# A change to a kernel

A Trainium2 kernel in raw Bass. Each change is traced through the code before it is run; then its result is given, and at the end why.

## The inputs

The reference program's inputs, by name, type and shape:

~~~text
L0_attn_x: float32 [4, 512, 256]
L0_attn_wq_codes: float32 [256, 2048]
L0_attn_wq_scales: float32 [8, 2048]
L0_attn_bq: float32 [2048]
L0_attn_wk_codes: float32 [256, 2048]
L0_attn_wk_scales: float32 [8, 2048]
L0_attn_bk: float32 [2048]
L0_attn_wv_codes: float32 [256, 2048]
L0_attn_wv_scales: float32 [8, 2048]
L0_attn_bv: float32 [2048]
L0_attn_wo_codes: float32 [2048, 256]
L0_attn_wo_scales: float32 [64, 256]
L0_attn_bo: float32 [256]
L0_ffn_W: float32 [256, 256]
L0_ffn_gate_w: float32 [8, 256]
L0_ffn_A: float32 [8, 16, 256]
L0_ffn_B: float32 [8, 256, 16]
L0_c: float32 [4, 256]
L0_wmod: float32 [256, 1536]
~~~

## The kernel

This version passes the check below. Parts that the changes do not touch are left out, as marked.

~~~python
import concourse.bass as bass
from concourse import mybir
from contextlib import ExitStack
def kernel_body(
    nc: bass.Bass,
    x: bass.AP,
    wq_codes: bass.AP,
    wq_scales: bass.AP,
    bq: bass.AP,
    wk_codes: bass.AP,
    wk_scales: bass.AP,
    bk: bass.AP,
    wv_codes: bass.AP,
    wv_scales: bass.AP,
    bv: bass.AP,
    wo_codes: bass.AP,
    wo_scales: bass.AP,
    bo: bass.AP,
    ffn_w: bass.AP,
    gate_w: bass.AP,
    lora_a: bass.AP,
    lora_b: bass.AP,
# ... lines 23 to 25 left out
):
    f32 = mybir.dt.float32
    f32r = mybir.dt.float32r
    ALU = mybir.AluOpType
    ACT = mybir.ActivationFunctionType
    AX = mybir.AxisListType
    B, S, D = x.shape
    FEAT = wq_codes.shape[1]
    HD = 128
    P = 128
    PAIRS = FEAT // (2 * HD)
    PW = 2 * HD
    DC = D // P
    QT = S // P
    BLK = D // wq_scales.shape[0]
    NB = P // BLK
    SPB = 2
    SPP = SPB * B
    EXP, RANK = lora_a.shape[0], lora_a.shape[1]
    ER = EXP * RANK
    O = ffn_w.shape[0]
    LORA_ALPHA = 16.0
    EPS = 1e-5
    MODS = wmod.shape[1] // P
    SA, CA, GA, SB, CB, GB = (DC * i for i in range(6))
    NT = B * QT
    SCORE_SCALE = float(HD) ** -0.5
    assert D == 256 and S == 512 and ER == P and B == 4
    with ExitStack() as ctx:
        def sb(name, shape, dt=f32):
            return ctx.enter_context(nc.sbuf_tensor(name, shape, dt))
        def sem(name):
            return ctx.enter_context(nc.semaphore(name))
        ident = sb("ident", [P, P])
        x_nat = sb("x_nat", [P, NT, D])
        hT_hi = sb("hT_hi", [P, DC, B * S], f32r)
        hT_lo = sb("hT_lo", [P, DC, B * S], f32r)
        hT32 = sb("hT32", [P, 2, S])
# ... lines 64 to 66 left out
        w_hi = {m: sb(f"w{m}_hi", [P, 2, PW], f32r) for m in "qkvo"}
        w_lo = {m: sb(f"w{m}_lo", [P, 2, PW], f32r) for m in "qkvo"}
        stage = sb("stage", [P, 8, 2 * PW])
        def staged(i):
            return {m: stage[:, i + 2 * "qkvo".index(m)].rearrange("p (c n) -> p c n", c=2) for m in "qkvo"}
        codes, scales = staged(0), staged(1)
        w32 = scales
# ... lines 74 to 79 left out
        G = P // 32
# ... lines 81 to 94 left out
        NH = FEAT // P
        VECS = 3 * NH
        c_raw = sb("c_raw", [B * DC, P])
        vec_raw = sb("vec_raw", [VECS, P])
        vecT = sb("vecT", [P, VECS])
        bias = vecT[:, 0:3 * NH].rearrange("p (n h) -> p n h", n=3)
        bias_now = sb("bias_now", [P, 2, 2])
# ... lines 102 to 133 left out
        GROUPS = ((0, 1, 2), (3,))
        GT = 3 * QT
# ... lines 136 to 142 left out
        def bank(name):
            return ctx.enter_context(nc.psum_tensor(name, [P, S], f32))
        score_ps = [bank(f"score{i}") for i in range(QT)]
        qv_ps, ky_ps = bank("qv"), bank("ky")
        o_ps = [bank("o"), bank("y")]
# ... lines 148 to 151 left out
        ident_0, ident_ok, iota_ok, half_ok = (sem(n) for n in ("ident_0", "ident_ok", "iota_ok", "half_ok"))
        ld_c, c_tr, ld_vec, vec_tr, vec_ok, ld_wmod, ld_wmod2, ld_ffn = (
            sem(n) for n in ("ld_c", "c_tr", "ld_vec", "vec_tr", "vec_ok", "ld_wmod", "ld_wmod2", "ld_ffn"))
        ld_x_first, ld_b = sem("ld_x_first"), sem("ld_b")
        ld_x = [sem(f"ld_x{b}") for b in range(B)]
        ld_w = {m: sem(f"ld_w{m}") for m in "qkvo"}
        ld_w_first = {m: sem(f"ld_w{m}_first") for m in "qkvo"}
        c_exped, silu_step, mod_mm, mod_ok = (sem(n) for n in ("c_exped", "silu_step", "mod_mm", "mod_ok"))
        mod2_mm, guard_step, guard_ok, gate_tr, gate_ev, gate_kept, ld_ga, ld_gb = (
            sem(n) for n in ("mod2_mm", "guard_step", "guard_ok", "gate_tr", "gate_ev", "gate_kept", "ld_ga", "ld_gb"))
        bo_mm, bo_ok, bv_zero, ld_bo, bv_ok, ga_bo_ok = (sem(n) for n in ("bo_mm", "bo_ok", "bv_zero", "ld_bo", "bv_ok", "ga_bo_ok"))
        zb_ok, shift_ok, zin_ok, hb_hi = sem("zb_ok"), sem("shift_ok"), sem("zin_ok"), sem("hb_hi")
        end_tr, end_hi_ok, p_lo_dve = sem("end_tr"), sem("end_hi_ok"), sem("p_lo_dve")
# ... lines 165 to 167 left out
        bias_ok = sem("bias_ok")
        ffn_tr, ffn_ev = sem("ffn_tr"), sem("ffn_ev")
        ln_step, ln_var, ln_rstd, z_ok = (sem(n) for n in ("ln_step", "ln_var", "ln_rstd", "z_ok"))
        h_tr, h_ev, h_hi, h_lo = (sem(n) for n in ("h_tr", "h_ev", "h_hi", "h_lo"))
        w_prod = {m: sem(f"w{m}_prod") for m in "qkvo"}
        wq_scaled = sem("wq_scaled")
        w_hi_ok = {m: sem(f"w{m}_hi_ok") for m in "qkvo"}
        w_ok = {m: sem(f"w{m}_ok") for m in "qkvo"}
# ... lines 176 to 188 left out
        gate_dram = nc.dram_tensor("gate_rows", (B, 2, D), f32, kind="Internal").ap()
        mod_cols = wmod.rearrange("(c p) n -> p c n", p=P)
        CODES = dict(q=wq_codes, k=wk_codes, v=wv_codes, o=wo_codes)
        SCALES = dict(q=wq_scales, k=wk_scales, v=wv_scales, o=wo_scales)
        LDW = 16 * 3
        LDW_FIRST = 16 * 5
        INPUT_AT = {1: 2, 3: 3}
        INPUT_BANKS = {0: score_ps[2:4], 1: o_ps, 2: o_ps, 3: (o_ps[0], ky_ps)}
        def batch_of(s):
            return (s % SPP) // SPB
        def tokens(b):
            return slice(b * S, (b + 1) * S)
        def ag_view(u):
            return (qv_ps, ky_ps)[u][:, 0:2 * (ER + EXP)].rearrange("p (t n) -> p t n", t=2)
        def hwT_bank(b):
            return qv_ps
        MOVED = 16 * G * G
        def landed(p, s):
            return MOVED * (SPP // 2) * p + MOVED * (s // 2 + 1)
        def flat(v):
            return v.rearrange("p i k q -> p (i k q)")
        def turned(par, kt):
            return pT32[:, par, :, :, kt, :].rearrange("p a i q -> p i a q")
        def load_weights(queue, m, p):
            if m == "o":
                rows = CODES[m].rearrange("(h p) d -> p h d", p=P)
                queue.dma_start(codes[m][:, :, :], rows[:, bass.ds(2 * p, 2), :]).then_inc(ld_w[m], 16)
                for j in range(2):
                    start = 2 * NB * D * p + j * NB * D
                    src = bass.AP(SCALES[m].tensor, start, [[D, NB], [0, BLK], [1, D]])
                    queue.dma_start(scales[m][:, j], src).then_inc(ld_w[m], 16)
                return
            cols = CODES[m].rearrange("(c p) f -> p c f", p=P)
            queue.dma_start(codes[m][:, :, :], cols[:, :, bass.ds(PW * p, PW)]).then_inc(ld_w[m], 16)
            for c in range(DC):
                start = PW * p + c * NB * FEAT
                src = bass.AP(SCALES[m].tensor, start, [[FEAT, NB], [0, BLK], [1, PW]])
                queue.dma_start(scales[m][:, c], src).then_inc(ld_w[m], 16)
        def load_first(queue, m):
            if m == "o":
                rows = CODES[m].rearrange("(h p) d -> p h d", p=P)[:, 0:2]
                at, row, half = [BLK * a for a in range(NB)], D, NB * D
            else:
                rows = CODES[m].rearrange("(c p) f -> p c f", p=P)[:, :, 0:PW]
                at, row, half = [BLK * a for a in range(NB)], FEAT, NB * FEAT
            queue.dma_start(codes[m][:, :, :], rows).then_inc(ld_w_first[m], 16)
            for a in range(NB):
                src = bass.AP(SCALES[m].tensor, a * row, [[0, BLK], [half, 2], [1, PW]])
                queue.dma_start(scales[m][at[a]:at[a] + BLK], src).then_inc(ld_w_first[m], 16)
        def split(t, kt):
            return t[:, kt].rearrange("p (i a q) -> p i a q", i=QT, a=G)
        block = ctx.enter_context(nc.Block())
        @block.sync
        def _(sp):
            sp.dma_start(c_raw[:, :], cond.rearrange("b (c p) -> (b c) p", p=P)).then_inc(ld_c, 16)
            first = x[0].rearrange("(p t) d -> p t d", p=P)
            sp.dma_start(x_nat[:, 0:2], first[:, 0:2]).then_inc(ld_x_first, 16)
            sp.dma_start(x_nat[:, 2:QT], first[:, 2:QT]).then_inc(ld_x[0], 16)
            sp.dma_start(wmod_1, mod_cols[:, :, 0:GA * P]).then_inc(ld_wmod, 16)
            def load_x(b):
                sp.dma_start(x_nat[:, b * QT:(b + 1) * QT], x[b].rearrange("(p t) d -> p t d", p=P)).then_inc(ld_x[b], 16)
            load_first(sp, "q")
            load_first(sp, "k")
            load_x(1)
            load_first(sp, "v")
            load_x(2)
            load_first(sp, "o")
            load_x(3)
            sp.dma_start(wmod_2, mod_cols[:, :, GA * P:MODS * P]).then_inc(ld_wmod2, 16)
            def pair(p, first=False, last=False):
                for s in range(SPP - 1 if last else SPP):
                    n = SPP * p + s
                    par = s % 2
                    sp.wait_ge(pB_ok, QT * (n + 1))
                    for a in range(G):
                        for g in range(G):
                            sp.dma_start(flat(pT32[32 * g:32 * (g + 1), par, a]),
                                         flat(pB[32 * a:32 * (a + 1), par, g])).then_inc(p_land[par], 16)
# ... lines 267 to 270 left out
            for i in range(2 * B):
                sp.wait_ge(res_ok, i + 1)
                rows = out[i // 2].rearrange("(p t) d -> p t d", p=P)
                sp.dma_start(rows[:, 2 * (i % 2):2 * (i % 2) + 2], x_nat[:, 2 * i:2 * i + 2]).then_inc(stored, 16)
            sp.wait_ge(stored, 16 * 2 * B)
        @block.gpsimd
        def _(pool):
# ... lines 278 to 288 left out
            def inverse_std(i):
                pool.wait_ge(ln_var, i + 1)
                if 0 < i < 2 * B - 1:
                    pool.tensor_tensor(mv[:, i % B, :, 0], mv[:, i % B, :, 0], minus_one[:, :].to_broadcast([P, QT]),
                                       ALU.mult).then_inc(neg_ok, 1)
                pool.tensor_tensor(rstd[:, i % B], var_eps[:, i % B], minus_half[:, :].to_broadcast([P, QT]),
                                   ALU.pow).then_inc(ln_rstd, 1)
                if 0 < i < 2 * B - 1:
                    pool.wait_ge(ln_rstd, i + 1)
                    pool.wait_ge(neg_ok, i)
                    pool.tensor_tensor(shift[:, i % B], rstd[:, i % B], mv[:, i % B, :, 0], ALU.mult).then_inc(shift_ok, 1)
            def product(m, p):
                if isinstance(p, int) and p == 0:
                    pool.wait_ge(ld_w_first[m], LDW_FIRST)
                else:
                    pool.wait_ge(ld_w[m], LDW * p)
                if m == "q":
                    pool.wait_ge(wq_scaled, p)
                pool.tensor_tensor(w32[m][:, :, :], codes[m][:, :, :], scales[m][:, :, :], ALU.mult).then_inc(w_prod[m], 1)
            def parts(m, p, j):
                if m == "v":
                    cut, done = (slice(None), slice(None), slice(None)), p
                elif m == "o":
                    cut, done = (slice(None), j, slice(None)), 2 * p + j
                else:
                    cut, done = (slice(None), slice(None), slice(j * HD, (j + 1) * HD)), 2 * p + j
                pool.wait_ge(w_prod[m], p + 1)
                pool.tensor_tensor(w_hi[m][cut], w32[m][cut], one[:, 0:1].to_broadcast([P, PW]) if m == "o" else ones[:, 0:1].to_broadcast([P, 2, HD if m in "qk" else PW]), ALU.mult).then_inc(w_hi_ok[m], 1)
                pool.wait_ge(w_hi_ok[m], done + 1)
                pool.tensor_tensor(w_lo[m][cut], w32[m][cut], w_hi[m][cut].bitcast(f32), ALU.subtract).then_inc(w_ok[m], 1)
            def input_lo(b):
                for c in range(DC):
                    if b < 2:
                        pool.wait_ge(h_hi, DC * b + c + 1)
                    else:
                        pool.wait_ge(hb_hi, DC * (b - 2) + c + 1)
                    pool.tensor_tensor(hT_lo[:, c, tokens(b)], hT32[:, c], hT_hi[:, c, tokens(b)].bitcast(f32),
                                       ALU.subtract).then_inc(h_lo, 1)
            def v_low(count, par, half):
                pool.wait_ge(v_hi_ok, count)
                pool.wait_ge(v_ok, count)
                pool.tensor_tensor(v_lo[:, par, 2 * half:2 * half + 2], v32[:, half],
                                   v_hi[:, par, 2 * half:2 * half + 2].bitcast(f32), ALU.subtract).then_inc(v_lo_ok, 1)
            def prob_low(n, par, kts=range(QT)):
                for kt in kts:
                    pool.wait_ge(p_hi_ok, QT * n + kt + 1)
                    pool.tensor_tensor(split(pT_lo, kt), turned(par, kt), split(pT_hi, kt).bitcast(f32),
                                       ALU.subtract).then_inc(p_lo_ok, 1)
            inverse_std(0)
            parts("q", 0, 0)
            product("k", 0)
            parts("k", 0, 0)
            parts("q", 0, 1)
            inverse_std(1)
            product("v", 0)
            parts("v", 0, 0)
            parts("k", 0, 1)
            v_low(1, 0, 0)
            def gate(b):
                pool.wait_ge(y_ok, QT * (SPP * (PAIRS - 1) + SPB * (b + 1)))
                pool.wait_ge(ld_ga, 16)
                pool.tensor_tensor(y_acc[:, b * QT:(b + 1) * QT], y_acc[:, b * QT:(b + 1) * QT],
                                   ga_row[:, b:b + 1].to_broadcast([P, QT, D]), ALU.mult).then_inc(yg_ok[b], 1)
            def add_gated_bo(b):
                pool.wait_ge(ld_ga, 16)
                pool.wait_ge(bo_ok, 1)
                if b >= 2:
                    pool.wait_ge(xb_ok[b - 2], 1)
                pool.tensor_tensor(ga_bo[:, b % 2], ga_row[:, b], bo_row[:, :], ALU.mult).then_inc(ga_bo_ok, 1)
                pool.wait_ge(ga_bo_ok, b + 1)
                pool.tensor_tensor(x_nat[:, b * QT:(b + 1) * QT], x_nat[:, b * QT:(b + 1) * QT],
                                   ga_bo[:, b % 2:b % 2 + 1].to_broadcast([P, QT, D]), ALU.add).then_inc(xb_ok[b], 1)
            def times_gb(b):
                pool.wait_ge(ffn_ev, 2)
                pool.wait_ge(ld_gb, 16)
                pool.tensor_tensor(w_gb[b], wT[:, :, :], gb_row[:, b:b + 1].to_broadcast([P, DC, O]), ALU.mult).then_inc(wg_ok[b], 1)
                pool.tensor_tensor(b_gb[b], bT[:, :], gb_row[:, b], ALU.mult).then_inc(wg_ok[b], 1)
            def pair(p, first=False, last=False):
                for s in range(SPP):
# ... lines 368 to 427 left out
            N = SPP * PAIRS
            def weighted_rows(b):
                g = (0, 0, 0, 1)[b]
                pool.wait_ge(wmat_ok, g + 1)
                rows = lora[b].rearrange("p t (e r) -> p (t e) r", e=EXP)
                weights = wmat[:, b * QT:(b + 1) * QT].rearrange("p t e -> p (t e)")
                pool.tensor_tensor(rows, rows, weights.unsqueeze(2).to_broadcast([P, QT * EXP, RANK]), ALU.mult).then_inc(hw_ok, 1)
# ... lines 435 to 438 left out
            rows = slice(2 * QT, 3 * QT)
            pool.tensor_tensor(x_nat[:, rows], y_acc[:, rows], x_nat[:, rows], ALU.add).then_inc(x1_ok, 1)
            inverse_std(B + 2)
            inverse_std(B + 3)
# ... lines 443 to 445 left out
        def _(act):
            for i, vec in enumerate((bq, bk, bv)):
                act.dma_start(vec_raw[i * NH:(i + 1) * NH, :], vec.rearrange("(h p) -> h p", p=P)).then_inc(ld_vec, 16)
            act.wait_ge(bv_zero, 1)
            act.dma_start(bv_wo[0:1], bo.rearrange("(o d) -> o d", o=1)).then_inc(ld_bo, 16)
            act.wait_ge(c_tr, 1)
            act.activation(c_exp[:, :], o_ps[0][:, 0:B * DC], ACT.Exp, scale=-1.0).then_inc(c_exped, 1)
            def scale_codes(p):
                act.wait_ge(ld_w["q"], LDW * p)
                act.wait_ge(w_prod["q"], p)
                act.activation(codes["q"][:, :, :], codes["q"][:, :, :], ACT.Copy, scale=SCORE_SCALE).then_inc(wq_scaled, 1)
            act.wait_ge(mod_mm, 1)
            act.activation(modT[:, SA:SA + DC], ky_ps[:, 0:DC * B].rearrange("p (j b) -> p j b", b=B), ACT.Copy).then_inc(mod_ok, 1)
            act.activation(modT[:, CA:CA + DC], ky_ps[:, DC * B:2 * DC * B].rearrange("p (j b) -> p j b", b=B), ACT.Copy,
                           bias=1.0).then_inc(mod_ok, 1)
            act.wait_ge(mod_ok, 2)
            def input_high(b, c, bank):
                act.wait_ge(h_tr, DC * b + c + 1)
                if b:
                    act.wait_ge(h_lo, DC * (b - 1) + c + 1)
                act.activation(hT32[:, c], bank[:, :], ACT.Identity, bias=modT[:, SA + c, b:b + 1],
                               scale=modT[:, CA + c, b:b + 1]).then_inc(h_ev, 1)
            for c in range(DC):
                input_high(0, c, score_ps[2 + c])
            act.wait_ge(vec_ok, 2)
            act.activation(bias_now[:, 0:2], bias[:, 0:2, 0:2], ACT.Copy).then_inc(bias_ok, 1)
            act.wait_ge(bias_ok, 1)
            def q_high(count, j):
                act.wait_ge(q_mm, count)
                act.activation(q_hi[:, :], qv_ps[:, :], ACT.Identity, bias=bias_now[:, 0, j:j + 1]).then_inc(q_hi_ok, 1)
            def k_high(count, j):
                act.wait_ge(k_mm, count)
                act.activation(k_hi[:, :], ky_ps[:, :], ACT.Identity, bias=bias_now[:, 1, j:j + 1]).then_inc(k_hi_ok, 1)
            def v_out(count, par, half, bank=qv_ps):
                act.wait_ge(v_mm, count)
                ps = bank[:, :].rearrange("p (t f) -> p t f", t=2)
                act.activation(v_hi[:, par, 2 * half:2 * half + 2, :], ps, ACT.Copy).then_inc(v_hi_ok, 1)
                if not (isinstance(count, int) and count <= 2):
                    act.wait_ge(v_lo_ok, count - 2)
                act.activation(v32[:, half], ps, ACT.Copy).then_inc(v_ok, 1)
            def o_high(count, bank=o_ps[0]):
                act.wait_ge(o_mm, count)
                act.activation(o_hi[:, :], bank[:, :], ACT.Copy).then_inc(o_hi_ok, 1)
            def prob_high(par, have, to=pT_hi):
                act.wait_ge(p_land[par], have)
                for kt in range(QT):
                    act.activation(split(to, kt), turned(par, kt), ACT.Copy).then_inc(p_hi_ok, 1)
            def mod_columns(first, count):
                return o_ps[1][:, first * B:(first + count) * B].rearrange("p (j b) -> p j b", b=B)
            def normalise(b, tiles):
                act.wait_ge(shift_ok, b)
                if b >= 2:
                    act.wait_ge(h_tr, DC * (b - 1))
                for t in tiles:
                    act.activation(z[:, b % 2, t], x_nat[:, b * QT + t], ACT.Identity, bias=shift[:, b, t:t + 1],
                                   scale=rstd[:, b, t:t + 1]).then_inc(zin_ok, 1)
            def input_cast(b, c):
                act.wait_ge(h_ev, DC * b + c + 1)
                act.activation(hT_hi[:, c, tokens(b)], hT32[:, c], ACT.Copy).then_inc(hb_hi, 1)
            def ffn_normalise(b):
                act.wait_ge(shift_ok, B + b)
                for t in range(QT):
                    act.activation(z_2[:, t] if b == 2 else z[:, b % 2, t], x_nat[:, b * QT + t], ACT.Identity, bias=shift[:, b, t:t + 1],
                                   scale=rstd[:, b, t:t + 1]).then_inc(zb_ok, 1)
            def ffn_input_out(b, c, bank):
                act.wait_ge(z2_tr, DC * b + (c + 1 if b else DC))
                act.activation(h2T[b][:, c], bank[:, :], ACT.Identity, bias=modT[:, SB + c, b:b + 1],
                               scale=modT[:, CB + c, b:b + 1]).then_inc(z2_ev, 1)
            def lora_out(b):
                if b == 0:
                    act.wait_ge(v_lo_ok, SPP * PAIRS)
                for u in range(2):
                    act.wait_ge(ag_mm, 2 * b + u + 1)
                    t = b * QT + 2 * u
                    act.activation(lora[b][:, 2 * u:2 * u + 2], ag_view(u)[:, :, 0:ER], ACT.Copy).then_inc(ag_ev, 1)
                    act.activation(logit[:, t:t + 2], ag_view(u)[:, :, ER:ER + EXP], ACT.Copy).then_inc(ag_ev, 1)
# ... lines 522 to 633 left out
            N = SPP * PAIRS
            def odds(g):
                act.wait_ge(margin_ok, g + 1)
                gt = QT * len(GROUPS[g])
                act.activation(top[:, 4, 0:gt], top[:, 3, 0:gt], ACT.Exp).then_inc(e2_ok, 1)
            def weighted_lora_out(b):
                act.wait_ge(hw_tr, b + 1)
                act.activation(hwT[b], hwT_bank(b)[:, :], ACT.Copy).then_inc(hwT_ok, 1)
            def ffn_input_high(b):
                for c in range(DC):
                    ffn_input_out(b, c, (qv_ps, ky_ps)[c])
# ... lines 645 to 664 left out
        def _(dve):
# ... lines 666 to 672 left out
            def link(ins):
                steps[0] += 1
                ins.then_inc(ln_step, 1)
                dve.wait_ge(ln_step, steps[0])
            def row_statistics(b, t):
                dve.bn_stats(stats[:, b, t], x_nat[:, b * QT + t]).then_inc(ln_step, 1)
                steps[0] += 1
            def variances(b):
                dve.wait_ge(ln_step, steps[0])
                for t in range(QT):
                    dve.bn_aggr(mv[:, b, t], stats[:, b, t]).then_inc(ln_step, 1)
                steps[0] += QT
                dve.wait_ge(ln_step, steps[0])
                dve.tensor_scalar(var_eps[:, b], mv[:, b, :, 1], EPS, None, ALU.add).then_inc(ln_var, 1)
            def statistics(b):
                for t in range(QT):
                    row_statistics(b, t)
                variances(b)
            def normalise(i):
                b = i % B
                dve.wait_ge(ln_rstd, i + 1)
                for t in range(QT):
                    dve.scalar_tensor_tensor(out=z[:, b % 2, t], in0=x_nat[:, b * QT + t], scalar=mv[:, b, t, 0:1],
                                             in1=rstd[:, b, t:t + 1].to_broadcast([P, D]), op0=ALU.subtract,
                                             op1=ALU.mult).then_inc(z_ok, 1)
            def input_hi(b, c):
                dve.wait_ge(h_ev, DC * b + c + 1)
                dve.tensor_copy(hT_hi[:, c, tokens(b)], hT32[:, c]).then_inc(h_hi, 1)
            def input_lo(b, c):
                dve.wait_ge(h_hi, DC * b + c + 1)
                dve.tensor_tensor(hT_lo[:, c, tokens(b)], hT32[:, c], hT_hi[:, c, tokens(b)].bitcast(f32),
                                  ALU.subtract).then_inc(h_lo, 1)
            def magnitude_guard(part):
                v = modT[:, :, :].rearrange("p (t k) b -> p t k b", t=2)[:, :, GA:GA + DC]
                tmp = [guard[:, i] for i in range(2)]
                if part == 0:
                    dve.wait_ge(mod_ok, 5)
                    dve.tensor_scalar(tmp[0], v, -1.0, None, ALU.mult).then_inc(guard_step, 1)
                elif part == 1:
                    dve.wait_ge(guard_step, 1)
                    dve.scalar_tensor_tensor(out=tmp[0], in0=tmp[0], scalar=0.25, in1=v, op0=ALU.max, op1=ALU.max).then_inc(guard_step, 1)
                elif part == 2:
                    dve.tensor_scalar(tmp[1], v, 0.0, 2.0, ALU.is_ge, ALU.mult).then_inc(guard_step, 1)
                else:
                    dve.wait_ge(guard_step, 3)
                    dve.scalar_tensor_tensor(out=v, in0=tmp[1], scalar=-1.0, in1=tmp[0], op0=ALU.add,
                                             op1=ALU.mult).then_inc(guard_ok, 1)
            for t in range(QT):
                if t % 2 == 0:
                    dve.wait_ge((ld_x_first, ld_x[0])[t // 2], 16)
                row_statistics(0, t)
            variances(0)
            normalise(0)
            dve.wait_ge(ld_w_first["q"], LDW_FIRST)
            dve.scalar_tensor_tensor(out=w32["q"][:, :, :], in0=codes["q"][:, :, :], scalar=SCORE_SCALE, in1=scales["q"][:, :, :],
                                     op0=ALU.mult, op1=ALU.mult).then_inc(w_prod["q"], 1)
            for c in range(DC):
                input_hi(0, c)
                input_lo(0, c)
            dve.wait_ge(vec_tr, 1)
            dve.tensor_copy(vecT[:, NH:VECS], o_ps[1][:, NH:VECS]).then_inc(vec_ok, 1)
            dve.tensor_scalar(vecT[:, 0:NH], o_ps[1][:, 0:NH], SCORE_SCALE, None, ALU.mult).then_inc(vec_ok, 1)
            dve.wait_ge(vec_ok, 2)
            dve.wait_ge(ld_x[1], 16)
            statistics(1)
            def q_low(count, head):
                dve.wait_ge(q_hi_ok, count)
                dve.scalar_tensor_tensor(out=q_lo[:, :], in0=qv_ps[:, :], scalar=bias[:, 0, head], in1=q_hi[:, :].bitcast(f32),
                                         op0=ALU.add, op1=ALU.subtract).then_inc(q_ok, 1)
            def k_low(count, head):
                dve.wait_ge(k_hi_ok, count)
                dve.scalar_tensor_tensor(out=k_lo[:, :], in0=ky_ps[:, :], scalar=bias[:, 1, head], in1=k_hi[:, :].bitcast(f32),
                                         op0=ALU.add, op1=ALU.subtract).then_inc(k_ok, 1)
            def o_low(count, bank=o_ps[0]):
                dve.wait_ge(o_hi_ok, count)
                dve.tensor_tensor(o_lo[:, :], bank[:, :], o_hi[:, :].bitcast(f32), ALU.subtract).then_inc(o_ok, 1)
            def bv_through_wo(p, heads=range(2)):
                dve.wait_ge(w_prod["o"], p + 1)
                for j in heads:
                    bv_j = bias[:, 2, bass.ds(2 * p + j, 1)]
                    if isinstance(p, int) and p == 0 and j == 0:
                        dve.wait_ge(ld_bo, 16)
                    else:
                        dve.wait_ge(bv_ok, 2 * p + j)
                    dve.scalar_tensor_tensor(out=bv_wo, in0=w32["o"][:, j], scalar=bv_j, in1=bv_wo,
                                             op0=ALU.mult, op1=ALU.add).then_inc(bv_ok, 1)
            def y_view(t, banks):
                return banks[t // 2][:, (t % 2) * D:(t % 2 + 1) * D]
            def y_add(n, b, ring, fresh, banks=y_ps):
                dve.wait_ge(inv_ok, n + 1)
                for t in range(QT):
                    if t % 2 == 0:
                        dve.wait_ge(y_mm, DC * n + t // 2 + 1)
                    rows = y_acc[:, b * QT + t]
                    if fresh:
                        dve.tensor_scalar(rows, y_view(t, banks), inv_sum[:, ring, t:t + 1], None, ALU.mult).then_inc(y_ok, 1)
                    else:
                        dve.scalar_tensor_tensor(out=rows, in0=y_view(t, banks), scalar=inv_sum[:, ring, t:t + 1], in1=rows,
                                                 op0=ALU.mult, op1=ALU.add).then_inc(y_ok, 1)
            q_low(1, slice(0, 1))
            k_low(1, slice(0, 1))
            def head_slice(p, s):
                if s < 0:
                    h = 2 * p + s
                elif s >= SPP:
                    h = 2 * p + 2
                else:
                    h = 2 * p + s % 2
                return bass.ds(h, 1)
            def gate(b):
                dve.wait_ge(ld_ga, 16)
                dve.wait_ge(y_ok, QT * (SPP * (PAIRS - 1) + SPB * (b + 1)))
                dve.tensor_tensor(y_acc[:, b * QT:(b + 1) * QT], y_acc[:, b * QT:(b + 1) * QT],
                                  ga_row[:, b:b + 1].to_broadcast([P, QT, D]), ALU.mult).then_inc(yg_ok[b], 1)
            def attended(b):
                dve.wait_ge(yg_ok[b], 1)
                dve.wait_ge(xb_ok[b], 1)
                rows = slice(b * QT, (b + 1) * QT)
                dve.tensor_tensor(x_nat[:, rows], y_acc[:, rows], x_nat[:, rows], ALU.add).then_inc(x1_ok, 1)
                dve.wait_ge(x1_ok, b + 1)
            def prob_low(n, par, kts):
                for kt in kts:
                    dve.wait_ge(p_hi_ok, QT * n + kt + 1)
                    dve.tensor_tensor(split(end_lo[:, 0], kt), turned(par, kt), split(end_hi[:, 0], kt).bitcast(f32),
                                      ALU.subtract).then_inc(p_lo_dve, 1)
# ... lines 798 to 802 left out
                    def maximum(i):
                        dve.wait_ge(s_mm, QT * n + i + 1)
                        dve.tensor_reduce(neg_max[:, i:i + 1], score_ps[i][:, :], AX.X, ALU.max,
                                          negate=True).then_inc(max_ok, 1)
                    def inverse():
                        dve.wait_ge(exp_ok, QT * (n + 1))
                        dve.reciprocal(inv_sum[:, s % 4], row_sum[:, s % 2]).then_inc(inv_ok, 1)
                    def turn(i):
                        dve.wait_ge(exp_ok, QT * n + i + 1)
                        if i == 0 and not early:
                            dve.wait_ge(p_land[s % 2], landed(p, s - 2))
                        if i == QT - 1 and not early:
                            dve.wait_ge(p_lo_ok, QT * (n - 1))
                        dve.transpose(pB[:, s % 2, :, i].rearrange("p g k q -> p k g q"),
                                      prob[:, i].rearrange("p (k g q) -> p k g q", k=QT, g=G)).then_inc(pB_ok, 1)
# ... lines 818 to 871 left out
            N = SPP * PAIRS
            chained = [0]
            def chain(ins):
                chained[0] += 1
                ins.then_inc(router_step, 1)
                dve.wait_ge(router_step, chained[0])
            def wide(v):
                return v.unsqueeze(2).to_broadcast([P, v.shape[1], EXP])
# ... lines 880 to 884 left out
                def row(i):
                    return top[:, i, 0:gt]
                def first_greatest(src, most, hot):
                    chain(dve.tensor_reduce(most, src, AX.X, ALU.max))
                    chain(dve.tensor_tensor(cand_, src, wide(most), ALU.is_equal))
                    chain(dve.scalar_tensor_tensor(out=cand_, in0=cand_, scalar=-float(EXP), in1=iota_,
                                                   op0=ALU.mult, op1=ALU.add))
                    chain(dve.tensor_reduce(row(7), cand_, AX.X, ALU.min))
                    chain(dve.tensor_tensor(hot, cand_, wide(row(7)), ALU.is_equal))
# ... lines 894 to 908 left out
            def residual(b):
                for i in range(2 * b, 2 * b + 2):
                    dve.wait_ge(f_mm, i + 1)
                    dve.tensor_tensor(x_nat[:, 2 * i:2 * i + 2], f_banks[i][:, :].rearrange("p (t d) -> p t d", t=2),
                                      x_nat[:, 2 * i:2 * i + 2], ALU.add).then_inc(res_ok, 1)
            dve.wait_ge(iota_ok, EXP)
            dve.wait_ge(v_lo_ok, N)
            def end_low(kt):
                dve.wait_ge(end_hi_ok, kt + 1)
                dve.tensor_tensor(end_lo[:, 1, kt], end_ps[kt][:, :], end_hi[:, 1, kt].bitcast(f32), ALU.subtract).then_inc(p_lo_dve, 1)
# ... lines 919 to 937 left out
        def _(pe):
            def three(dst, a, b_, first, last):
                (a_hi, a_lo), (b_hi, b_lo) = a, b_
                pe.matmul(dst, a_hi, b_hi, start=first, stop=False)
                pe.matmul(dst, a_hi, b_lo, start=False, stop=False)
                return pe.matmul(dst, a_lo, b_hi, start=False, stop=last)
            pe.wait_ge(ident_ok, 1)
            pe.wait_ge(ld_c, 16)
            pe.transpose(o_ps[0][:, 0:B * DC], c_raw[:, :], ident[0:B * DC, 0:B * DC]).then_inc(c_tr, 1)
            for i in range(20):
                pe.transpose(score_ps[0][:, (i % QT) * P:(i % QT + 1) * P], ident[:, :], ident[:, :])
            pe.wait_ge(ld_wmod, 16)
            pe.wait_ge(silu_ok, 1)
            silu = c_silu[:, :].rearrange("p (b c) -> p c b", c=DC)
            for j in range(SA, GA):
                for c in range(DC):
                    ins = pe.matmul(ky_ps[:, j * B:(j + 1) * B], wmod_1[:, c, j * P:(j + 1) * P], silu[:, c],
                                    start=(c == 0), stop=(c == DC - 1))
            ins.then_inc(mod_mm, 1)
            def transpose_input(b):
                if b == 0:
                    pe.wait_ge(z_ok, QT)
                else:
                    pe.wait_ge(zin_ok, QT * b)
                banks = INPUT_BANKS[b]
                for c in range(DC):
                    for t in range(QT):
                        ins = pe.transpose(banks[c][:, t * P:(t + 1) * P], z[:, b % 2, t, c * P:(c + 1) * P], ident[:, :])
                    ins.then_inc(h_tr, 1)
            transpose_input(0)
            pe.wait_ge(ld_vec, 16 * 3)
            pe.transpose(o_ps[1][:, 0:VECS], vec_raw[:, :], ident[0:VECS, 0:VECS]).then_inc(vec_tr, 1)
            for i in range(14):
                pe.transpose(score_ps[0][:, (i % QT) * P:(i % QT + 1) * P], ident[:, :], ident[:, :])
            def project(dst, m, j, b, by_half=False):
                for c in range(DC):
                    if by_half:
                        pe.wait_ge(h_lo, c + 1)
                    cut = (slice(None), c, slice(j * HD, (j + 1) * HD))
                    ins = three(dst[:, :], (w_hi[m][cut], w_lo[m][cut]),
                                (hT_hi[:, c, tokens(b)], hT_lo[:, c, tokens(b)]), c == 0, c == DC - 1)
                return ins
            def project_v(b, half, bank=qv_ps, tiles=range(2)):
                for t in tiles:
                    first = b * S + (2 * half + t) * P
                    for c in range(DC):
                        cut = (slice(None), c, slice(first, first + P))
                        ins = three(bank[:, t * PW:(t + 1) * PW], (hT_hi[cut], hT_lo[cut]),
                                    (w_hi["v"][:, c], w_lo["v"][:, c]), c == 0, c == DC - 1)
                return ins
            pe.wait_ge(w_ok["q"], 1)
            project(qv_ps, "q", 0, 0, True).then_inc(q_mm, 1)
            pe.wait_ge(w_ok["k"], 1)
            pe.wait_ge(mod_ok, 2)
            project(ky_ps, "k", 0, 0).then_inc(k_mm, 1)
            for i in range(10):
                pe.transpose(score_ps[0][:, (i % QT) * P:(i % QT + 1) * P], ident[:, :], ident[:, :])
            def weighted(n, vpar, j):
                for kt in range(QT):
                    pe.wait_ge(p_lo_ok, QT * n + kt + 1)
                    cut = (slice(None), vpar, kt, slice(j * HD, (j + 1) * HD))
                    ins = three(o_ps[0][:, :], (v_hi[cut], v_lo[cut]), (pT_hi[:, kt], pT_lo[:, kt]), kt == 0, kt == QT - 1)
                ins.then_inc(o_mm, 1)
            def weighted_end(j, bank):
                for kt in range(QT):
                    pe.wait_ge(p_lo_dve, QT * j + kt + 1)
                    cut = (slice(None), (B - 1) % 2, kt, slice(j * HD, (j + 1) * HD))
                    ins = three(bank[:, :], (v_hi[cut], v_lo[cut]), (end_hi[:, j, kt], end_lo[:, j, kt]), kt == 0, kt == QT - 1)
                ins.then_inc(o_mm, 1)
            def end_transposes():
                pe.wait_ge(exp_ok, QT * SPP * PAIRS)
                pe.wait_ge(ag_ev, QT)
                for kt in range(QT):
                    for i in range(QT):
                        ins = pe.transpose(end_ps[kt][:, i * P:(i + 1) * P], prob[:, i, kt * P:(kt + 1) * P], ident[:, :])
                    ins.then_inc(end_tr, 1)
            def out_project(t, j, banks=y_ps):
                cut = (slice(None), slice(t * P, (t + 1) * P))
                ins = three(banks[t // 2][:, (t % 2) * D:(t % 2 + 1) * D], (o_hi[cut], o_lo[cut]),
                            (w_hi["o"][:, j], w_lo["o"][:, j]), True, True)
                if t % 2:
                    ins.then_inc(y_mm, 1)
            def modulation_columns(part):
                for j in range(2 * part, 2 * part + 2):
                    for c in range(DC):
                        ins = pe.matmul(o_ps[1][:, j * B:(j + 1) * B], wmod_2[:, c, j * P:(j + 1) * P], silu[:, c],
                                        start=(c == 0), stop=(c == DC - 1))
                return ins
            def gate_rows(bank):
                for i, m in enumerate((GA, GA + 1, GB, GB + 1)):
                    ins = pe.transpose(bank[0:B, i * P:(i + 1) * P], modT[:, m, :], ident[:, :])
                return ins
            def bo_everywhere():
                pe.wait_ge(bv_ok, 2 * PAIRS)
                pe.matmul(ky_ps[:, 0:D], one[:, 0:1].to_broadcast([P, P]), bv_wo, start=True, stop=True).then_inc(bo_mm, 1)
            def ffn_dense_weights():
                pe.wait_ge(ld_ffn, 16 * 3)
                for c in range(DC):
                    for r in range(O // P):
                        ins = pe.transpose(ky_ps[:, c * O + r * P:c * O + (r + 1) * P], w_raw[:, r, c * P:(c + 1) * P], ident[:, :])
                ins.then_inc(ffn_tr, 1)
            def ffn_router_weights():
                for c in range(DC):
                    at = c * (ER + EXP)
                    pe.transpose(ky_ps[:, at:at + ER], a_raw[:, c * P:(c + 1) * P], ident[:, :])
                    ins = pe.transpose(ky_ps[:, at + ER:at + ER + EXP], g_raw[:, c * P:(c + 1) * P], ident[0:EXP, 0:EXP])
                ins.then_inc(ffn_tr, 1)
            def ffn_lora_weights():
                pe.wait_ge(ld_b, 16 * (O // P))
                for r in range(O // P):
                    ins = pe.transpose(o_ps[0][:, r * P:(r + 1) * P], b_raw[:, r].rearrange("p e r -> p (e r)"), ident[:, :])
                ins.then_inc(ffn_tr, 1)
# ... lines 1050 to 1062 left out
            def lora_rows(b):
                pe.wait_ge(z2_ev, DC * (b + 1))
                for t in range(QT):
                    for c in range(DC):
                        ins = pe.matmul(ag_view(t // 2)[:, t % 2], h2T[b][:, c, t * P:(t + 1) * P], agT[:, c],
                                        start=(c == 0), stop=(c == DC - 1))
                    if t % 2:
                        ins.then_inc(ag_mm, 1)
            def f_tile(b, k):
                return f_banks[2 * b + k // 2][:, (k % 2) * D:(k % 2 + 1) * D]
            def dense(b, half):
                pe.wait_ge(wg_ok[b], 2)
                for k in range(2 * half, 2 * half + 2):
                    for c in range(DC):
                        ins = pe.matmul(f_tile(b, k), h2T[b][:, c, k * P:(k + 1) * P], w_gb[b][:, c],
                                        start=(c == 0 and k % 2 == 0), stop=False)
                ins.then_inc(dense_mm, 1)
            def lora_transpose(b):
                pe.wait_ge(hw_ok, b + 1)
                if b:
                    pe.wait_ge(hwT_ok, b)
                for t in range(QT):
                    ins = pe.transpose(hwT_bank(b)[:, t * P:(t + 1) * P], lora[b][:, t], ident[:, :])
                ins.then_inc(hw_tr, 1)
            def lora_add(b):
                pe.wait_ge(hwT_ok, b + 1)
                for k in range(QT):
                    ins = pe.matmul(f_tile(b, k), hwT[b][:, k * P:(k + 1) * P], b_gb[b], start=False, stop=(k % 2 == 1))
                    if k % 2:
                        ins.then_inc(f_mm, 1)
# ... lines 1093 to 1205 left out
            N = SPP * PAIRS
# ... lines 1207 to 1242 left out
_INS = ["L0_attn_x", "L0_attn_wq_codes", "L0_attn_wq_scales", "L0_attn_bq", "L0_attn_wk_codes", "L0_attn_wk_scales",
        "L0_attn_bk", "L0_attn_wv_codes", "L0_attn_wv_scales", "L0_attn_bv", "L0_attn_wo_codes", "L0_attn_wo_scales",
        "L0_attn_bo", "L0_ffn_W", "L0_ffn_gate_w", "L0_ffn_A", "L0_ffn_B", "L0_c", "L0_wmod"]
_OUTS = [((4, 512, 256), "float32")]
def kernel(**inputs):
# ... lines 1248 to 1253 left out
    for name in _INS:
        a = _np.ascontiguousarray(inputs[name])
        arrays[f"in_{name}_dram"] = a
        args.append(nc.dram_tensor(f"in_{name}_dram", a.shape, _mybir.dt.from_np(a.dtype), kind="ExternalInput").ap())
    for i, (shape, dtype) in enumerate(_OUTS):
        dt = _mybir.dt.from_np(_np.dtype(dtype))
        args.append(nc.dram_tensor(f"out_{i}_dram", shape, dt, kind="ExternalOutput").ap())
# ... lines 1261 to 1265 left out
~~~

## The check

Each version is built for the chip and then run in the instruction-level simulator with its race detector on. The run must end, and the outputs must be finite and agree with the reference within bounds. A version can fail by a data race, a semaphore race, a deadlock, NaN or inf, wrong values, a read of memory that it has not written, or a refusal by the build. The simulator fills memory that was never written with NaN and refuses most reads of bytes that still belong to an earlier tile.

## Change 1, to the kernel above

~~~diff
--- before.py
+++ after.py
@@ -155,7 +155,9 @@
         ld_x_first, ld_b = sem("ld_x_first"), sem("ld_b")
         ld_x = [sem(f"ld_x{b}") for b in range(B)]
         ld_w = {m: sem(f"ld_w{m}") for m in "qkvo"}
-        ld_w_first = {m: sem(f"ld_w{m}_first") for m in "qkvo"}
+        ld_w_first = {m: sem(f"ld_w{m}_first") for m in "vo"}
+        ld_head = {m: sem(f"ld_head_{m}") for m in "qk"}
+        w_half, h0_hi = {m: sem(f"w{m}_half") for m in "qk"}, sem("h0_hi")
         c_exped, silu_step, mod_mm, mod_ok = (sem(n) for n in ("c_exped", "silu_step", "mod_mm", "mod_ok"))
         mod2_mm, guard_step, guard_ok, gate_tr, gate_ev, gate_kept, ld_ga, ld_gb = (
             sem(n) for n in ("mod2_mm", "guard_step", "guard_ok", "gate_tr", "gate_ev", "gate_kept", "ld_ga", "ld_gb"))
@@ -226,15 +228,21 @@
                 queue.dma_start(scales[m][:, c], src).then_inc(ld_w[m], 16)
         def load_first(queue, m):
             if m == "o":
-                rows = CODES[m].rearrange("(h p) d -> p h d", p=P)[:, 0:2]
-                at, row, half = [BLK * a for a in range(NB)], D, NB * D
+                rows, row, half = CODES[m].rearrange("(h p) d -> p h d", p=P)[:, 0:2], D, NB * D
             else:
-                rows = CODES[m].rearrange("(c p) f -> p c f", p=P)[:, :, 0:PW]
-                at, row, half = [BLK * a for a in range(NB)], FEAT, NB * FEAT
+                rows, row, half = CODES[m].rearrange("(c p) f -> p c f", p=P)[:, :, 0:PW], FEAT, NB * FEAT
             queue.dma_start(codes[m][:, :, :], rows).then_inc(ld_w_first[m], 16)
             for a in range(NB):
                 src = bass.AP(SCALES[m].tensor, a * row, [[0, BLK], [half, 2], [1, PW]])
-                queue.dma_start(scales[m][at[a]:at[a] + BLK], src).then_inc(ld_w_first[m], 16)
+                queue.dma_start(scales[m][BLK * a:BLK * (a + 1)], src).then_inc(ld_w_first[m], 16)
+        def load_head(queue, m, j):
+            cols = slice(j * HD, (j + 1) * HD)
+            queue.dma_start(codes[m][:, :, cols], CODES[m].rearrange("(c p) f -> p c f", p=P)[:, :, cols]).then_inc(ld_head[m], 16)
+            for a in range(NB):
+                src = bass.AP(SCALES[m].tensor, a * FEAT + j * HD, [[0, BLK], [NB * FEAT, 2], [1, HD]])
+                queue.dma_start(scales[m][BLK * a:BLK * (a + 1), :, cols], src).then_inc(ld_head[m], 16)
+        def head_cut(j):
+            return slice(None), slice(None), slice(j * HD, (j + 1) * HD)
         def split(t, kt):
             return t[:, kt].rearrange("p (i a q) -> p i a q", i=QT, a=G)
         block = ctx.enter_context(nc.Block())
@@ -247,10 +255,12 @@
             sp.dma_start(wmod_1, mod_cols[:, :, 0:GA * P]).then_inc(ld_wmod, 16)
             def load_x(b):
                 sp.dma_start(x_nat[:, b * QT:(b + 1) * QT], x[b].rearrange("(p t) d -> p t d", p=P)).then_inc(ld_x[b], 16)
-            load_first(sp, "q")
-            load_first(sp, "k")
+            load_head(sp, "q", 0)
+            load_head(sp, "k", 0)
             load_x(1)
             load_first(sp, "v")
+            load_head(sp, "q", 1)
+            load_head(sp, "k", 1)
             load_x(2)
             load_first(sp, "o")
             load_x(3)
@@ -312,14 +322,17 @@
                     cut, done = (slice(None), j, slice(None)), 2 * p + j
                 else:
                     cut, done = (slice(None), slice(None), slice(j * HD, (j + 1) * HD)), 2 * p + j
-                pool.wait_ge(w_prod[m], p + 1)
+                if isinstance(p, int) and p == 0 and m in "qk" and j == 0:
+                    pool.wait_ge(w_half[m], 1)
+                else:
+                    pool.wait_ge(w_prod[m], p + 1)
                 pool.tensor_tensor(w_hi[m][cut], w32[m][cut], one[:, 0:1].to_broadcast([P, PW]) if m == "o" else ones[:, 0:1].to_broadcast([P, 2, HD if m in "qk" else PW]), ALU.mult).then_inc(w_hi_ok[m], 1)
                 pool.wait_ge(w_hi_ok[m], done + 1)
                 pool.tensor_tensor(w_lo[m][cut], w32[m][cut], w_hi[m][cut].bitcast(f32), ALU.subtract).then_inc(w_ok[m], 1)
             def input_lo(b):
                 for c in range(DC):
-                    if b < 2:
-                        pool.wait_ge(h_hi, DC * b + c + 1)
+                    if b == 1:
+                        pool.wait_ge(h_hi, c + 2)
                     else:
                         pool.wait_ge(hb_hi, DC * (b - 2) + c + 1)
                     pool.tensor_tensor(hT_lo[:, c, tokens(b)], hT32[:, c], hT_hi[:, c, tokens(b)].bitcast(f32),
@@ -336,12 +349,10 @@
                                        ALU.subtract).then_inc(p_lo_ok, 1)
             inverse_std(0)
             parts("q", 0, 0)
-            product("k", 0)
-            parts("k", 0, 0)
+            product("v", 0)
+            inverse_std(1)
+            parts("v", 0, 0)
             parts("q", 0, 1)
-            inverse_std(1)
-            product("v", 0)
-            parts("v", 0, 0)
             parts("k", 0, 1)
             v_low(1, 0, 0)
             def gate(b):
@@ -454,6 +465,8 @@
                 act.wait_ge(ld_w["q"], LDW * p)
                 act.wait_ge(w_prod["q"], p)
                 act.activation(codes["q"][:, :, :], codes["q"][:, :, :], ACT.Copy, scale=SCORE_SCALE).then_inc(wq_scaled, 1)
+            act.wait_ge(vec_ok, 2)
+            act.activation(bias_now[:, 0:2], bias[:, 0:2, 0:2], ACT.Copy).then_inc(bias_ok, 1)
             act.wait_ge(mod_mm, 1)
             act.activation(modT[:, SA:SA + DC], ky_ps[:, 0:DC * B].rearrange("p (j b) -> p j b", b=B), ACT.Copy).then_inc(mod_ok, 1)
             act.activation(modT[:, CA:CA + DC], ky_ps[:, DC * B:2 * DC * B].rearrange("p (j b) -> p j b", b=B), ACT.Copy,
@@ -467,8 +480,10 @@
                                scale=modT[:, CA + c, b:b + 1]).then_inc(h_ev, 1)
             for c in range(DC):
                 input_high(0, c, score_ps[2 + c])
-            act.wait_ge(vec_ok, 2)
-            act.activation(bias_now[:, 0:2], bias[:, 0:2, 0:2], ACT.Copy).then_inc(bias_ok, 1)
+            act.wait_ge(h_ev, 2)
+            act.activation(hT_hi[:, 1, tokens(0)], hT32[:, 1], ACT.Copy).then_inc(h0_hi, 1)
+            act.wait_ge(w_half["k"], 1)
+            act.activation(w_hi["k"][head_cut(0)], w32["k"][head_cut(0)], ACT.Copy).then_inc(w_hi_ok["k"], 1)
             act.wait_ge(bias_ok, 1)
             def q_high(count, j):
                 act.wait_ge(q_mm, count)
@@ -699,7 +714,10 @@
                 dve.wait_ge(h_ev, DC * b + c + 1)
                 dve.tensor_copy(hT_hi[:, c, tokens(b)], hT32[:, c]).then_inc(h_hi, 1)
             def input_lo(b, c):
-                dve.wait_ge(h_hi, DC * b + c + 1)
+                if c:
+                    dve.wait_ge(h0_hi, 1)
+                else:
+                    dve.wait_ge(h_hi, 1)
                 dve.tensor_tensor(hT_lo[:, c, tokens(b)], hT32[:, c], hT_hi[:, c, tokens(b)].bitcast(f32),
                                   ALU.subtract).then_inc(h_lo, 1)
             def magnitude_guard(part):
@@ -722,16 +740,24 @@
                     dve.wait_ge((ld_x_first, ld_x[0])[t // 2], 16)
                 row_statistics(0, t)
             variances(0)
-            normalise(0)
-            dve.wait_ge(ld_w_first["q"], LDW_FIRST)
-            dve.scalar_tensor_tensor(out=w32["q"][:, :, :], in0=codes["q"][:, :, :], scalar=SCORE_SCALE, in1=scales["q"][:, :, :],
-                                     op0=ALU.mult, op1=ALU.mult).then_inc(w_prod["q"], 1)
-            for c in range(DC):
-                input_hi(0, c)
-                input_lo(0, c)
             dve.wait_ge(vec_tr, 1)
             dve.tensor_copy(vecT[:, NH:VECS], o_ps[1][:, NH:VECS]).then_inc(vec_ok, 1)
             dve.tensor_scalar(vecT[:, 0:NH], o_ps[1][:, 0:NH], SCORE_SCALE, None, ALU.mult).then_inc(vec_ok, 1)
+            normalise(0)
+            def head_product(m, j):
+                dve.wait_ge(ld_head[m], LDW_FIRST * (j + 1))
+                cut = head_cut(j)
+                dve.scalar_tensor_tensor(out=w32[m][cut], in0=codes[m][cut], scalar=SCORE_SCALE if m == "q" else 1.0,
+                                         in1=scales[m][cut], op0=ALU.mult,
+                                         op1=ALU.mult).then_inc(w_prod[m] if j else w_half[m], 1)
+            head_product("q", 0)
+            head_product("k", 0)
+            input_hi(0, 0)
+            input_lo(0, 0)
+            input_lo(0, 1)
+            dve.wait_ge(w_hi_ok["k"], 1)
+            dve.tensor_tensor(w_lo["k"][head_cut(0)], w32["k"][head_cut(0)], w_hi["k"][head_cut(0)].bitcast(f32),
+                              ALU.subtract).then_inc(w_ok["k"], 1)
             dve.wait_ge(vec_ok, 2)
             dve.wait_ge(ld_x[1], 16)
             statistics(1)
@@ -771,6 +797,8 @@
                                                  op0=ALU.mult, op1=ALU.add).then_inc(y_ok, 1)
             q_low(1, slice(0, 1))
             k_low(1, slice(0, 1))
+            head_product("q", 1)
+            head_product("k", 1)
             def head_slice(p, s):
                 if s < 0:
                     h = 2 * p + s
@@ -946,6 +974,8 @@
             pe.transpose(o_ps[0][:, 0:B * DC], c_raw[:, :], ident[0:B * DC, 0:B * DC]).then_inc(c_tr, 1)
             for i in range(20):
                 pe.transpose(score_ps[0][:, (i % QT) * P:(i % QT + 1) * P], ident[:, :], ident[:, :])
+            pe.wait_ge(ld_vec, 16 * 3)
+            pe.transpose(o_ps[1][:, 0:VECS], vec_raw[:, :], ident[0:VECS, 0:VECS]).then_inc(vec_tr, 1)
             pe.wait_ge(ld_wmod, 16)
             pe.wait_ge(silu_ok, 1)
             silu = c_silu[:, :].rearrange("p (b c) -> p c b", c=DC)
@@ -965,9 +995,7 @@
                         ins = pe.transpose(banks[c][:, t * P:(t + 1) * P], z[:, b % 2, t, c * P:(c + 1) * P], ident[:, :])
                     ins.then_inc(h_tr, 1)
             transpose_input(0)
-            pe.wait_ge(ld_vec, 16 * 3)
-            pe.transpose(o_ps[1][:, 0:VECS], vec_raw[:, :], ident[0:VECS, 0:VECS]).then_inc(vec_tr, 1)
-            for i in range(14):
+            for i in range(5):
                 pe.transpose(score_ps[0][:, (i % QT) * P:(i % QT + 1) * P], ident[:, :], ident[:, :])
             def project(dst, m, j, b, by_half=False):
                 for c in range(DC):
@@ -990,7 +1018,7 @@
             pe.wait_ge(w_ok["k"], 1)
             pe.wait_ge(mod_ok, 2)
             project(ky_ps, "k", 0, 0).then_inc(k_mm, 1)
-            for i in range(10):
+            for i in range(8):
                 pe.transpose(score_ps[0][:, (i % QT) * P:(i % QT + 1) * P], ident[:, :], ident[:, :])
             def weighted(n, vpar, j):
                 for kt in range(QT):
~~~

### Trace

1. The diff in order.
- Semaphores: `ld_w_first` keeps only v and o. New are `ld_head[q,k]`, `w_half[q,k]` and `h0_hi`.
- `load_first`: the list `at` is folded away, and rows, row and half are unchanged. New `load_head(queue, m, j)` loads columns j*128 to j*128+128 of codes and scales. `head_cut(j)` names the same columns.
- Sync queue: q and k come as head 0 first, then `load_x(1)`, v, then head 1 of q and k.
- Pool: `parts` for q/k at p=0, j=0 waits `w_half`. `input_lo(1)` waits `h_hi` c+2. `product("k", 0)` and `parts("k", 0, 0)` are gone, and v moves up.
- ACT: `bias_now` moves before `mod_mm`. ACT now casts `hT_hi[:, 1, tokens(0)]` and `w_hi["k"]` head 0.
- DVE: the vecT copies move before `normalise(0)`. `head_product` and the w_lo k head 0 subtraction are new. `input_hi(0, 1)` is removed.
- PE: the vec_raw transpose moves before the wmod matmuls, and the filler transposes on score_ps[0] shrink from 14 to 5 and from 10 to 8.

2. `load_first` and the `load_head` counts. LDW_FIRST is 16*5 = 80. One load gives one codes DMA plus NB scale DMAs, and the passing count fixes NB = 4, BLK = 32. `load_head` also issues 1 + 4 DMAs, so each head adds 80, and two heads bring `ld_head[m]` to 160. Scale source for head j: start a*FEAT + j*128, dims [32 repeats, 2 halves at 4*FEAT, 128]. The destination is `scales[m][32a:32a+32, :, cols]`, shape [32, 2, 128]. The shapes agree, and j*HD lands on the right columns.

3. Does in-place w32 (it is `scales`) meet a later DMA? `head_product("q", 0)` writes columns 0:128 of scales. The head 1 DMAs write columns 128:256 of both halves. The bytes are disjoint, so neither the product nor Pool's read of head 0 touches them.

4. Which increments can meet the head 0 wait? The wait is `dve.wait_ge(ld_head[m], LDW_FIRST * (j + 1))`, which is 80 for j=0 and 160 for j=1. The sync queue runs `load_head(sp, "q", 0)`, `load_head(sp, "k", 0)`, `load_x(1)`, `load_first(sp, "v")`, `load_head(sp, "q", 1)` with no wait_ge anywhere among them. The ten q DMAs can therefore all be in flight, all incrementing `ld_head["q"]`.
Take head 0 with four of its five DMAs landed and the fifth, say `scales["q"][96:128, :, 0:128]`, missing a few engines: the semaphore stands near 64 plus a part. The codes DMA of head 1 can supply up to 16 more and bring it to 80.
The Trainium skill's DMA page says that completion is not FIFO per issuing engine, that HWDGE posts 16 − k at once without waiting for data, and that two in-flight DMAs sharing one semaphore can pass a wait early. The 32-row scale DMAs use k = 16, and so do the 128-row codes, so no immediate credit is needed; the engines simply finish independently.
Does anything on DVE's side gate the head 1 issue? DVE's wait at 80 is an outcome the queue never looks at. No line closes this. The wait at 80 can be met by increments of a different load, and `head_product("q", 0)` could then read codes or scales whose DMA has not landed.

5. Is the same pattern present elsewhere in the printed code? `ld_x_first` and `ld_x[0]` are separate, `ld_wmod` and `ld_wmod2` are separate, and `ld_vec` is waited at its full 48. `ld_w_first` is waited at its full 80. The old q and k loads had one semaphore each with no later user. `p_land` is refilled only after `pB_ok`, and DVE's `turn` waits for the landed count two iterations back. So the sharing in `ld_head` is new, for q and for k alike.

6. `w_hi_ok["k"]` now has two writers. ACT increments to 1. Pool's `parts("k", 0, 1)` waits `w_prod["k"]` 1, which comes from DVE's `head_product("k", 1)`. That stands in DVE order after DVE's own wait `w_hi_ok["k"]` 1. Pool's increment cannot meet that wait, and Pool's wait for 2 (done = 1) needs both. `w_ok["k"]`: DVE makes 1, Pool makes 2 later through the same chain. PE's wait for 1 is met by DVE alone.

7. `h_hi`. Batch 0 now gives one increment, `input_hi(0, 0)`. Batch 1 gives the second and third, and Pool waits c+2 = 2 and 3. The counts match. `h0_hi` covers chunk 1: ACT waits `h_ev` 2, casts and increments, and DVE's `input_lo(0, 1)` waits 1. PE's `by_half` waits `h_lo` 1 and 2, the second of which follows h0_hi. ACT's overwrite of hT32[:, 1] for batch 1 waits `h_lo` 2, after both reads.

8. Moved vec work. PE writes o_ps[1] and increments `vec_tr`; DVE reads it after `vec_tr` 1. PE's following writes go to ky_ps, score_ps and qv_ps. The next o_ps[1] user is `transpose_input(1)`, behind `zin_ok` from ACT's `normalise(1)`, which is behind ACT's `vec_ok` 2. `bias_now` reads vecT after `vec_ok` 2, when both halves are written.

9. Deadlock walk. PE reaches vec_tr needing only ident, `ld_c` and `ld_vec`. DVE needs x and vec_tr, then `ln_rstd` 1 from Pool, whose first call is `inverse_std(0)`. ACT waits `vec_ok`, then `mod_mm`. The line producing `silu_ok` is left out; its DVE portion could only sit in lines 666 to 672, ahead of the change.
DVE's `h0_hi` wait follows from ACT after `h_tr` 2. ACT's `w_half["k"]` comes before that in DVE order. Pool: `parts("q", 0, 0)`, v, then `inverse_std(1)` needs `ln_var` 2, which DVE reaches without Pool. `parts("q", 0, 1)` needs `w_prod["q"]` 1, after q_low and k_low, which need only head 0 on PE. The printed lines show no cycle.

10. New operands. ACT Copy from fp32 SBUF into f32r SBUF is legal and read back through bitcast. The DVE ops use SBUF operands on all partitions, starting in one quadrant. `scalar=1.0` for k leaves the product exact. `w_prod` stands at 1 for q and k after the head 1 products, so later waits at p keep their meaning; the reload waits in `pair` are left out.

11. Weighing. Counts, aliasing, banks and the order of engines hold. The fault is step 4: `ld_head[q]` and `ld_head[k]` are each incremented by ten DMAs with no wait between the groups, yet waited at the midpoint 80. This is independent of unseen lines. A detector would meet it at `dve.wait_ge(ld_head["q"], 80)`, ahead of the data race on codes and scales that follows from it. The forecast is a semaphore race. The remaining doubt is whether the detector treats DMAs of one queue as ordered.

Verdict before the run: it fails with a semaphore race (chance of passing: 13 in 100).

### Result

The version failed with a semaphore race.

~~~text
SemaphoreRace: SP (I-72) increments semaphore 124:ld_head_q from 80 to 96 and is not ordered after DVE (I-2221)'s wait for it >= 80, which can be met by SP (I-56) (incremented it to 16), SP (I-57) (incremented it to 32), SP (I-58) (incremented it to 48), SP (I-59) (incremented it to 64), SP (I-60) (incremented it to 80) and also by SP (I-57) (incremented it to 32), SP (I-58) (incremented it to 48), SP (I-59) (incremented it to 64), SP (I-60) (incremented it to 80) and this update: on hardware the wait may pass after either.
~~~

## Trying a fix

Step 4 found it: SP's I-72, a head 1 DMA, can stand in for head 0's I-56 at DVE's `ld_head_q` wait for 80. Each head needs its own semaphore, for k too; delaying the head 1 DMAs would give up their overlap.

~~~diff
--- before.py
+++ after.py
@@ -157,5 +157,5 @@
         ld_w = {m: sem(f"ld_w{m}") for m in "qkvo"}
         ld_w_first = {m: sem(f"ld_w{m}_first") for m in "vo"}
-        ld_head = {m: sem(f"ld_head_{m}") for m in "qk"}
+        ld_head = {m: [sem(f"ld_head_{m}{j}") for j in range(2)] for m in "qk"}
         w_half, h0_hi = {m: sem(f"w{m}_half") for m in "qk"}, sem("h0_hi")
         c_exped, silu_step, mod_mm, mod_ok = (sem(n) for n in ("c_exped", "silu_step", "mod_mm", "mod_ok"))
@@ -238,8 +238,8 @@
         def load_head(queue, m, j):
             cols = slice(j * HD, (j + 1) * HD)
-            queue.dma_start(codes[m][:, :, cols], CODES[m].rearrange("(c p) f -> p c f", p=P)[:, :, cols]).then_inc(ld_head[m], 16)
+            queue.dma_start(codes[m][:, :, cols], CODES[m].rearrange("(c p) f -> p c f", p=P)[:, :, cols]).then_inc(ld_head[m][j], 16)
             for a in range(NB):
                 src = bass.AP(SCALES[m].tensor, a * FEAT + j * HD, [[0, BLK], [NB * FEAT, 2], [1, HD]])
-                queue.dma_start(scales[m][BLK * a:BLK * (a + 1), :, cols], src).then_inc(ld_head[m], 16)
+                queue.dma_start(scales[m][BLK * a:BLK * (a + 1), :, cols], src).then_inc(ld_head[m][j], 16)
         def head_cut(j):
             return slice(None), slice(None), slice(j * HD, (j + 1) * HD)
@@ -746,5 +746,5 @@
             normalise(0)
             def head_product(m, j):
-                dve.wait_ge(ld_head[m], LDW_FIRST * (j + 1))
+                dve.wait_ge(ld_head[m][j], LDW_FIRST)
                 cut = head_cut(j)
                 dve.scalar_tensor_tensor(out=w32[m][cut], in0=codes[m][cut], scalar=SCORE_SCALE if m == "q" else 1.0,
~~~

Each semaphore now receives exactly five increments of 16, and its only wait is for all 80, so no other load can meet it. The patch adds two semaphores; the kernel's total is partly left out. The larger risk is a second fault behind the first, in the moved casts or in a left-out reload. Steps 6, 7 and 9 found none in the printed lines, so a pass is likely. Chance of passing: 85 in 100.

The patched version passed the check.

The run confirms that one semaphore per head removes the race, with the rest of the change in place; the patched version was not run on a chip. The patch cures the fault: each wait of 80 now needs all five DMAs of its own head. It adds no wait and gives up no overlap, only two more semaphores. The q and k hunks were tested together, so the run proves neither alone. The printed code shows no other place to mend.

## Why change 1 failed

An increment that a wait does not count, but that can stand in for one that it counts, is safe only when it is ordered after the wait or after the increments that the wait counts. The Trainium skill's DMA page supplies the reason that queue order is not enough: completion is not FIFO per issuing engine. Before the change, each first load had its own semaphore, awaited at its full total. On a chip, `head_product("q", 0)` could multiply codes or scales not yet landed (not run).

The trace in hindsight. Step 4 decided it, and its counts and its k = 16 claim hold for the 32-row and 128-row transfers.

Step 9 is false in "which DVE reaches without Pool": `ln_var` 2 comes from `statistics(1)`, after `normalise(0)`, which waits `ln_rstd` 1 from Pool's `inverse_std(0)`. That call comes earlier on Pool, so no cycle follows.

Step 9 guesses at the left-out `silu_ok` lines; steps 7 and 8 rest on left-out calls for batch 1. The failing run settles the doubt over DMAs of one queue: their increments are not taken as ordered. The patched version keeps the other reordering, so the doubts over deadlock and counts close under the simulator.

To carry over. When one load is split into parts that share a semaphore, check that every later part's increments are ordered after the wait on an intermediate total, or after the increments that the wait counts; otherwise that total does not show that the first part has landed.
